# Attention softmax bound: row maximum, scaling and lift folded into one Vector instruction, with the ScalarE step and its semaphore removed

A Trainium2 kernel in raw Bass, reviewed for correctness before it was run.

## The reference

~~~python
import numpy as np
import jax
import jax.numpy as jnp
def _softmax(x, axis=-1):
    return jax.nn.softmax(x, axis=axis)
def _gelu(x):
    return jax.nn.gelu(x, approximate=True)
def _silu(x):
    return jax.nn.silu(x)
def _sigmoid(x):
    return jax.nn.sigmoid(x)
def _layernorm(x, axis=-1, eps=1e-05):
    m = jnp.mean(x, axis=axis, keepdims=True)
    v = jnp.var(x, axis=axis, keepdims=True)
    return (x - m) / jnp.sqrt(v + eps)
def _scatter_add(tgt, idx, src, axis=0):
    return tgt.at[idx].add(src)
def _segment_sum(src, seg, n):
    return jax.ops.segment_sum(src, seg, n)
kernel_name = 'mk_seq_postln_d1_jaxref_r4_bf6818'
def setup_inputs(seed: int=0):
    np.random.seed(seed)
    _w = jnp.asarray
    def _L0_attn_setup():
        import jax, jax.numpy as jnp
        import numpy as np
        DIM = 256
        HEADS = 16
        HEAD_DIM = DIM // HEADS
        SCALE = HEAD_DIM ** (-0.5)
        def apply_rope(x, theta=10000.0):
            n, d = (x.shape[2], x.shape[3])
            seq = jnp.arange(n, dtype=jnp.float32)
            inv = 1.0 / theta ** (jnp.arange(0, d, 2, dtype=jnp.float32) / d)
            freqs = seq[:, None] * inv[None, :]
            cos = jnp.cos(freqs)[None, None]
            sin = jnp.sin(freqs)[None, None]
            x1, x2 = jnp.split(x, 2, axis=-1)
            return jnp.concatenate([x1 * cos - x2 * sin, x1 * sin + x2 * cos], axis=-1)
        key = jax.random.key(seed)
        ks = jax.random.split(key, 7)
        s = DIM ** (-0.5)
        return {'x': jax.random.normal(ks[0], (2, 512, DIM), dtype=jnp.float32), 'Wqkv': jax.random.normal(ks[1], (3 * DIM, DIM), dtype=jnp.float32) * s, 'bqkv': jax.random.normal(ks[2], (3 * DIM,), dtype=jnp.float32) * 0.02, 'Wpre': jax.random.normal(ks[3], (HEADS, HEADS), dtype=jnp.float32) * HEADS ** (-0.5), 'Wpost': jax.random.normal(ks[4], (HEADS, HEADS), dtype=jnp.float32) * HEADS ** (-0.5), 'Wout': jax.random.normal(ks[5], (DIM, DIM), dtype=jnp.float32) * s, 'bout': jax.random.normal(ks[6], (DIM,), dtype=jnp.float32) * 0.02}
    _L0_attn_in = _L0_attn_setup()
    def _L0_ffn_setup():
        import jax, jax.numpy as jnp
        import numpy as np
        LN_EPS = 1e-05
        NORM_EPS = 1e-12
        def _layernorm(x, gamma, beta):
            mu = x.mean(axis=-1, keepdims=True)
            var = ((x - mu) ** 2).mean(axis=-1, keepdims=True)
            return (x - mu) * jax.lax.rsqrt(var + LN_EPS) * gamma + beta
        def _l2norm(x, axis):
            n = jnp.sqrt((x ** 2).sum(axis=axis, keepdims=True))
            return x / jnp.maximum(n, NORM_EPS)
        key = jax.random.key(seed)
        ks = jax.random.split(key, 4)
        B, N, D, E, S, H = (64, 64, 256, 16, 16, 64)
        x = jax.random.normal(ks[0], (B, N, D), dtype=jnp.float32)
        mu = jax.random.normal(ks[1], (D, E, S), dtype=jnp.float32) / np.sqrt(D)
        w1 = jax.random.normal(ks[2], (E, D, H), dtype=jnp.float32) * np.sqrt(2.0 / D)
        w2 = jax.random.normal(ks[3], (E, H, D), dtype=jnp.float32) * np.sqrt(2.0 / (H + D))
        return {'x': x, 'ln_gamma': jnp.ones((D,), jnp.float32), 'ln_beta': jnp.zeros((D,), jnp.float32), 'mu': mu, 'scale': jnp.ones((1,), jnp.float32), 'w1': w1, 'b1': jnp.zeros((E, H), jnp.float32), 'w2': w2, 'b2': jnp.zeros((E, D), jnp.float32)}
    _L0_ffn_in = _L0_ffn_setup()
    _d = {'L0_attn_x': _L0_attn_in['x'], 'L0_attn_Wqkv': _L0_attn_in['Wqkv'], 'L0_attn_bqkv': _L0_attn_in['bqkv'], 'L0_attn_Wpre': _L0_attn_in['Wpre'], 'L0_attn_Wpost': _L0_attn_in['Wpost'], 'L0_attn_Wout': _L0_attn_in['Wout'], 'L0_attn_bout': _L0_attn_in['bout'], 'L0_ffn_ln_gamma': _L0_ffn_in['ln_gamma'], 'L0_ffn_ln_beta': _L0_ffn_in['ln_beta'], 'L0_ffn_mu': _L0_ffn_in['mu'], 'L0_ffn_scale': _L0_ffn_in['scale'], 'L0_ffn_w1': _L0_ffn_in['w1'], 'L0_ffn_b1': _L0_ffn_in['b1'], 'L0_ffn_w2': _L0_ffn_in['w2'], 'L0_ffn_b2': _L0_ffn_in['b2']}
    _x0 = _d['L0_attn_x']
    _d['L0_attn_x'] = jax.random.normal(jax.random.fold_in(jax.random.key(seed), 1), (4, 2048, 256), dtype=_x0.dtype)
    del _x0
    return _d
def reference(L0_attn_x, L0_attn_Wqkv, L0_attn_bqkv, L0_attn_Wpre, L0_attn_Wpost, L0_attn_Wout, L0_attn_bout, L0_ffn_ln_gamma, L0_ffn_ln_beta, L0_ffn_mu, L0_ffn_scale, L0_ffn_w1, L0_ffn_b1, L0_ffn_w2, L0_ffn_b2):
    def _L0_attn_ref(x, Wqkv, bqkv, Wpre, Wpost, Wout, bout):
        import jax, jax.numpy as jnp
        import numpy as np
        DIM = 256
        HEADS = 16
        HEAD_DIM = DIM // HEADS
        SCALE = HEAD_DIM ** (-0.5)
        def apply_rope(x, theta=10000.0):
            n, d = (x.shape[2], x.shape[3])
            seq = jnp.arange(n, dtype=jnp.float32)
            inv = 1.0 / theta ** (jnp.arange(0, d, 2, dtype=jnp.float32) / d)
            freqs = seq[:, None] * inv[None, :]
            cos = jnp.cos(freqs)[None, None]
            sin = jnp.sin(freqs)[None, None]
            x1, x2 = jnp.split(x, 2, axis=-1)
            return jnp.concatenate([x1 * cos - x2 * sin, x1 * sin + x2 * cos], axis=-1)
        b, n, _ = x.shape
        qkv = x @ Wqkv.T + bqkv
        q, k, v = jnp.split(qkv, 3, axis=-1)
        reshape = lambda t: t.reshape(b, n, HEADS, HEAD_DIM).transpose(0, 2, 1, 3)
        q, k, v = (reshape(q), reshape(k), reshape(v))
        q = apply_rope(q)
        k = apply_rope(k)
        logits = jnp.einsum('bhid,bhjd->bhij', q, k) * SCALE
        logits = jnp.einsum('bhij,gh->bgij', logits, Wpre)
        attn = jax.nn.softmax(logits, axis=-1)
        attn = jnp.einsum('bhij,gh->bgij', attn, Wpost)
        out = jnp.einsum('bhij,bhjd->bhid', attn, v)
        out = out.transpose(0, 2, 1, 3).reshape(b, n, DIM)
        return out @ Wout.T + bout
    def _L0_ffn_ref(x, ln_gamma, ln_beta, mu, scale, w1, b1, w2, b2):
        import jax, jax.numpy as jnp
        import numpy as np
        LN_EPS = 1e-05
        NORM_EPS = 1e-12
        def _layernorm(x, gamma, beta):
            mu = x.mean(axis=-1, keepdims=True)
            var = ((x - mu) ** 2).mean(axis=-1, keepdims=True)
            return (x - mu) * jax.lax.rsqrt(var + LN_EPS) * gamma + beta
        def _l2norm(x, axis):
            n = jnp.sqrt((x ** 2).sum(axis=axis, keepdims=True))
            return x / jnp.maximum(n, NORM_EPS)
        B, N, D = x.shape
        _, E, S = mu.shape
        xn = _layernorm(x, ln_gamma, ln_beta)
        x_unit = _l2norm(xn, axis=-1)
        mu_unit = _l2norm(mu, axis=0)
        logits = jnp.einsum('bnd,des->bnes', x_unit * scale, mu_unit)
        dispatch = jax.nn.softmax(logits, axis=1)
        combine = jax.nn.softmax(logits.reshape(B, N, E * S), axis=-1).reshape(B, N, E, S)
        slot_in = jnp.einsum('bnd,bnes->besd', xn, dispatch)
        h = jax.nn.gelu(jnp.einsum('besd,edh->besh', slot_in, w1) + b1[None, :, None, :], approximate=False)
        slot_out = jnp.einsum('besh,ehd->besd', h, w2) + b2[None, :, None, :]
        out = jnp.einsum('besd,bnes->bnd', slot_out, combine)
        return out
    x = L0_attn_x
    x = _layernorm(x + _L0_attn_ref(x, L0_attn_Wqkv, L0_attn_bqkv, L0_attn_Wpre, L0_attn_Wpost, L0_attn_Wout, L0_attn_bout), axis=-1)
    x = _layernorm(x + _L0_ffn_ref(x, L0_ffn_ln_gamma, L0_ffn_ln_beta, L0_ffn_mu, L0_ffn_scale, L0_ffn_w1, L0_ffn_b1, L0_ffn_w2, L0_ffn_b2), axis=-1)
    return x
_drawn_inputs = setup_inputs
def setup_inputs(seed=0):
    import zlib
    import numpy as np
    out = dict(_drawn_inputs(seed))
    spreads = {'L0_ffn_ln_gamma': (1.0, 0.6),
     'L0_ffn_ln_beta': (0.0, 0.726),
     'L0_ffn_b1': (0.0, 0.8),
     'L0_ffn_b2': (0.0, 0.318)}
    factors = {'L0_attn_bqkv': 3.563,
     'L0_attn_bout': 2.7,
     'L0_ffn_mu': 8.0,
     'L0_ffn_w1': 4.74,
     'L0_ffn_w2': 3.887}
    for name, (base, spread) in spreads.items():
        noise = np.random.default_rng([zlib.crc32(name.encode()), seed]).standard_normal(out[name].shape)
        drawn = base * np.exp(spread * noise) if base else spread * noise
        out[name] = jnp.asarray(drawn.astype(out[name].dtype))
    for name, factor in factors.items():
        out[name] = (out[name] * factor).astype(out[name].dtype)
    return out
~~~

## The kernel before

This version passed the check below.

Parts that the change does not touch are left out, as marked.

~~~python
from contextlib import ExitStack
import math
import concourse.bass as bass
from concourse import mybir
import numpy as np
F32 = mybir.dt.float32
F32R = mybir.dt.float32r
F16 = mybir.dt.float16
I32 = mybir.dt.int32
ALU = mybir.AluOpType
ACT = mybir.ActivationFunctionType
X = mybir.AxisListType.X
P = 128
B, N, DIM = 4, 2048, 256
H, HD = 16, 16
HALF = HD // 2
KT = DIM // P
QI = P // H
HQ = QI // 2
HP = P // 2
TI = 16
NIT = N // (TI * QI)
TG = 8
GI = TG * QI
JT = N // P
NC = 4
CW = N // NC
NP = NC // 2
KQ = 2 * KT
JC = JT // NC
JH = JT // 2
LC = 3
NL = LC * CW
N2 = N // 2
GQ = H // 4
E, S, HID = 16, 16, 64
ES = E * S
EP = E // 2
PSCALE = 1024.0
LIFT = 14
RLIFT = 24
MDROP = PSCALE * 2.0 ** -RLIFT
ASCALE, KSCALE = 256.0, 16.0
SSCALE = 1.0 / (ASCALE * KSCALE)
LN_EPS = 1e-5
NORM_EPS2 = 1e-24
MAGIC = 1597463007.0
LOW = -3.0e38
NEWTON = 3
FIRST = dict(bias=1, y=4, residual=10, root1=(11, 4))
LATER = dict(norm=2, root2=(3, 4), turn_u=5, logits=6, keep=10, weigh=10, combine=10, turn_c=11)
LATER_END = dict(norm=2, root2=(3, 2), turn_u=6, logits=7, keep=8, weigh=8, combine=8, turn_c=9)
WHOLE = dict(bias=1, y=4, residual=5, root1=(6, 2), norm=11, root2=(12, 2), turn_u=13, logits=14, keep=15,
# ... lines 54 to 60 left out
def seq_layer(nc, x, xT, wqk, wv, bqk, bv, wpre, wpost, imask, wout, bout, gamma, beta, mu, scale,
              w1, b1, w2, b2, cos_t, sin_t, ident_d, out):
    ctx = ExitStack()
    with ctx:
        def sb(name, shape, dt=F32):
            return ctx.enter_context(nc.sbuf_tensor(name, shape, dt))
        def sem(name):
            return ctx.enter_context(nc.semaphore(name))
        d_x1 = nc.dram_tensor("d_x1", (B, NIT, P, DIM), F32).ap()
        d_xn = nc.dram_tensor("d_xn", (B, NIT, P, DIM), F32).ap()
        d_lg = nc.dram_tensor("d_lg", (B, NIT, P, ES), F32).ap()
        d_ct = nc.dram_tensor("d_ct", (B, NIT, P, KT, P), F32).ap()
        big = sb("big", [P, JT * H * GI])
        PT = big[:, :].bitcast(F16).rearrange("p (j g s i) -> p j g s i", j=JT, g=H, s=2)
        KH = sb("KH", [P, KQ, NP, CW], F16)
        KL = sb("KL", [P, KQ, NP, CW], F16)
        V = sb("V", [P, JT, H, 2, HD], F16)
        Q = sb("Q", [P, KT, N])
        AX = sb("AX", [P, TG, KQ, 2, P], F16)
# ... lines 80 to 88 left out
        wpost_s = sb("wpost_s", [P, H])
        imask_s = sb("imask_s", [P, QI])
        bqk_s = sb("bqk_s", [P, 6])
        bv_s = sb("bv_s", [P, DIM])
        wout_s = sb("wout_s", [P, GQ, DIM])
        bout_s = sb("bout_s", [P, DIM])
        gamma_s = sb("gamma_s", [P, DIM])
        beta_s = sb("beta_s", [P, DIM])
        scale_s = sb("scale_s", [P, 1])
        mu_s = sb("mu_s", [P, KT, ES])
        ident = sb("ident", [P, P])
        ones = sb("ones", [P, P])
        top = sb("top", [P, 2, 2])
        nb = sb("nb", [P, 2, 2])
        sums = sb("sums", [P, 2, 2])
        nm = sb("nm", [P, 2])
        ff = sb("ff", [P, 2, 2])
        ws = sb("ws", [P, 2, 2])
        rc = sb("rc", [P, 2])
        tot = sb("tot", [P, 2])
        rr = sb("rr", [P, 2, 2])
        rp = sb("rp", [P, 2, HP])
        ot = sb("ot", [P, GQ, P])
        xr = sb("xr", [P, DIM])
        xb = sb("xb", [P, DIM])
# ... lines 114 to 155 left out
        XN = part(JT * (DIM + 1)).rearrange("p (r d) -> p r d", r=JT)
        LG = pr[:, :, :].rearrange("p a n -> p (a n)").rearrange("p (r e) -> p r e", r=JT)
        CT = part(JT * ES).rearrange("p (r e) -> p r e", r=JT)
        MB = part(ES)
# ... lines 160 to 162 left out
        SO = part(KT * DIM).rearrange("p (k d) -> p k d", k=KT)
        HB = part(EP * S).rearrange("p (a s) -> p a s", a=EP)
# ... lines 165 to 172 left out
        psS = ctx.enter_context(nc.psum_tensor("psS", [P, NC, CW], F32))
        psP = ctx.enter_context(nc.psum_tensor("psP", [P, 2, CW], F32))
        psO = ctx.enter_context(nc.psum_tensor("psO", [P, CW], F32))
        psM = ctx.enter_context(nc.psum_tensor("psM", [P, CW], F32))
# ... lines 177 to 185 left out
        s_v = sem("s_v")
        s_vc = sem("s_vc")
        s_vh = sem("s_vh")
        s_vl = sem("s_vl")
        s_rk = sem("s_rk")
        s_kh = sem("s_kh")
        s_rq = sem("s_rq")
        s_er = sem("s_er")
        s_kp = sem("s_kp")
        s_A = sem("s_A")
        s_ax = [sem(f"s_ax{k}") for k in range(TG)]
        s_S = sem("s_S")
        s_mx = sem("s_mx")
        s_exp = sem("s_exp")
        s_nb = sem("s_nb")
        s_nm = sem("s_nm")
        s_ws = sem("s_ws")
        s_f = sem("s_f")
        s_tot = sem("s_tot")
        s_rec = sem("s_rec")
        s_r0 = sem("s_r0")
        s_rh = sem("s_rh")
        s_rp = sem("s_rp")
        s_rl = sem("s_rl")
        s_ph = sem("s_ph")
# ... lines 211 to 231 left out
        s_nrm = sem("s_nrm")
        s_E = sem("s_E")
        s_C = sem("s_C")
        s_CT = sem("s_CT")
        s_CTc = sem("s_CTc")
        s_st = sem("s_st")
        s_ld = sem("s_ld")
        s_ldc = sem("s_ldc")
        s_mp = sem("s_mp")
        s_md = sem("s_md")
        s_ma = sem("s_ma")
        s_out = sem("s_out")
        FROM_ONE = [s_A, s_nb, s_nm, s_ws, s_f, s_tot, s_rec, s_r0, s_rp, s_rh, s_rl, s_pl, s_plg, s_D, s_F, s_y, s_mx, s_exp, s_ph,
                    s_mh, s_ml, s_oc, s_CTc, s_t1, s_xb, s_st, s_nw, s_out, s_er]
        block = ctx.enter_context(nc.Block())
        wpost_2 = wpost.rearrange("(p two) g -> p two g", two=2)[:, 0, :]
        imask_2 = imask.rearrange("(p two) i -> p two i", two=2)[:, 0, :]
        CONSTS = [(wpre_s[:, :], wpre), (wpost_s[0:HP, :], wpost_2), (wpost_s[HP:P, :], wpost_2),
                  (imask_s[0:HP, :], imask_2), (imask_s[HP:P, :], imask_2), (bqk_s[:, 0:4], bqk),
                  (bqk_s[0:HP, 4:6], bqk[HP:P, 2:4]), (bqk_s[HP:P, 4:6], bqk[0:HP, 2:4]),
                  (bv_s[:, :], bv), (wout_s[:, :, :], wout), (bout_s[:, :], bout),
                  (gamma_s[:, :], gamma), (beta_s[:, :], beta), (scale_s[:, :], scale),
                  (mu_s[:, :, :], mu), (ident[:, :], ident_d)]
        def apart(e):
            e.sem_inc(s_carry, 1)
# ... lines 257 to 260 left out
        LEAD = TG - 1
        NW_DMA = 8 * 16
        NW = 8 * NEWTON + 1
        MP_MAXT, MP_MB, MP_SLOTS = 1, 2, 3
        MP_SIT, MP_H, MP_SO = 4, 5, 6
        MP = 6 + JT
        MD_CM, MD_DG = 1, 2
        MD_MB = 3
        MD_SUB = 4
        MD_REC, MD_SI, MD_SIT, MD_HB, MD_HZ, MD_SO = 9, 10, 11, 12, 13, 14
        MD_ROW = MD_SO
        MD_OUT = MD_ROW + 2 * JT + 1 + 3 + 4 * NEWTON
        MD = MD_OUT + 4
        MA = 6
        @block.sync
        def _(sp):
# ... lines 277 to 294 left out
            for b in range(B):
# ... lines 296 to 299 left out
                def row_load(r):
                    R = b * NIT + r
                    sp.wait_ge(s_xb, R + 1)
                    sp.dma_start(xr[:, :], x[b][r]).then_inc(s_xr, 16)
                def store_normed(r):
                    R = b * NIT + r
# ... lines 306 to 309 left out
                def store_routed(r):
                    R = b * NIT + r
# ... lines 312 to 315 left out
                def exchange(it, t):
                    T = (b * NIT + it) * TI + t
                    k8 = t % TG
                    sp.wait_ge(s_A, T * 4 + 4 + 1)
                    for half in range(2):
                        mine, other = slice(half * HP, (half + 1) * HP), slice((1 - half) * HP, (2 - half) * HP)
# ... lines 322 to 338 left out
                last = NIT - 1
                sp.wait_ge(s_A, tiles * 4 + 1)
                sp.dma_start(w1_s, w1).then_inc(s_ld, 16)
                sp.dma_start(w2_s, w2).then_inc(s_ld, 16)
                sp.wait_ge(s_st, (b + 1) * (64 * NIT) - 64 + 1)
                sp.wait_ge(s_pl, tiles * 2 + 1)
                sp.wait_ge(s_plg, tiles + 1)
                sp.dma_start(LG[:, 0:last, :], d_lg[b][0:last].rearrange("r p e -> p r e")).then_inc(s_ld, 16)
                sp.wait_ge(s_F, (b + 1) * (2 * NIT * NC) + NC)
                sp.dma_start(XN[:, 0:last, 0:DIM], d_xn[b][0:last].rearrange("r p d -> p r d")).then_inc(s_ld, 16)
                sp.dma_start(b1_s, b1).then_inc(s_ld, 16)
# ... lines 350 to 352 left out
                R = b * NIT + last
# ... lines 354 to 373 left out
        def _(g):
# ... lines 375 to 379 left out
            with g.Fori(0, B) as b:
                for c in range(NC):
# ... lines 382 to 395 left out
                    g.wait_ge(s_rq, base + 5)
                    g.tensor_tensor(Q[:, 1, n], tc, td, ALU.add).then_inc(s_rq, 1)
                g.wait_ge(s_rq, b * (6 * NC) + 6 * NC)
                g.wait_ge(s_kp, (b + 1) * (4 * NC))
                apart(g)
                def mixq(it, t, fresh):
                    T = (b * NIT + it) * TI + t
                    if not fresh:
                        g.wait_ge(s_S, T * 2 - (TG - 1) * 2)
                    g.wait_ge(s_A, T * 4 + 1)
                    for h in range(2):
                        i0 = it * (TI * QI) + (t * QI + h * HQ)
                        v = at[:, :, h * HP:(h + 1) * HP].rearrange("p k (g i) -> p k g i", g=H)
                        apart(g)
                        g.tensor_tensor(v, Q[:, :, bass.ds(i0, HQ)].unsqueeze(2).broadcast_to([P, KT, H, HQ]),
                                        wpre_q[:, :].unsqueeze(1).unsqueeze(3).broadcast_to([P, KT, H, HQ]),
                                        ALU.mult).then_inc(s_A, 1)
                def mixq_high(it, t):
                    T = (b * NIT + it) * TI + t
                    g.wait_ge(s_A, T * 4 + 2 + 1)
                    apart(g)
                    g.tensor_copy(AX[:, t % TG, 0:KT, 0, :], at[:, :, :]).then_inc(s_A, 1)
                def mixq_low(it, t):
                    T = (b * NIT + it) * TI + t
                    g.wait_ge(s_A, T * 4 + 3 + 1)
                    g.tensor_tensor(AX[:, t % TG, 0:KT, 1, :], at[:, :, :], AX[:, t % TG, 0:KT, 0, :],
                                    ALU.subtract).then_inc(s_A, 1)
                def add_bias(r):
                    R = b * NIT + r
                    g.wait_ge(s_xr, R * 16 + 16)
                    g.wait_ge(s_t1, R + 1)
                    g.tensor_tensor(xb[:, :], xr[:, :], bout_s[:, :], ALU.add).then_inc(s_xb, 1)
                def newton(r, n0, n1, v, y, z, last):
                    R = b * NIT + r
                    for n in range(n0, n1):
# ... lines 431 to 438 left out
                        elif m == 2:
                            apart(g)
                            g.tensor_scalar(z, z, -0.5, 1.5, ALU.mult, ALU.add).then_inc(s_nw, 1)
                        else:
                            g.tensor_tensor(y, y, z, ALU.mult).then_inc(s_nw, 1)
# ... lines 444 to 466 left out
                def low(T, t, early):
                    g.wait_ge(s_ph, T * 2 + 2 + 1)
                    if not early:
                        g.wait_ge(s_D, (T - 1) * 2 + 1)
                    g.tensor_tensor(pl[:, t % 2, NL:N], pr[:, t % 2, NL:N], ph[:, t % 2, NL:N],
                                    ALU.subtract).then_inc(s_plg, 1)
                def lower_bound(T, t):
                    p = t % 2
                    g.wait_ge(s_nb, T * 2 + 2 + 1)
                    apart(g)
                    g.tensor_scalar(nm[:, p:p + 1], nb[:, p, 0:1], nb[:, p, 1:2], None, ALU.min).then_inc(s_nm, 1)
                def total(T, t):
                    p = t % 2
                    g.wait_ge(s_exp, T * 2 + 2 + 1)
                    g.wait_ge(s_f, T + 1 + 1)
                    g.tensor_tensor(ws[:, p, :], sums[:, p, :], ff[:, p, :], ALU.mult).then_inc(s_ws, 1)
                    g.wait_ge(s_ws, T + 1 + 1)
                    g.tensor_tensor(tot[:, p:p + 1], ws[:, p, 0:1], ws[:, p, 1:2], ALU.add).then_inc(s_tot, 1)
                def weights(T, t):
                    p = t % 2
                    g.wait_ge(s_rec, T + 1 + 1)
                    g.tensor_tensor(rr[:, p, :], ff[:, p, :], rc[:, p:p + 1].broadcast_to([P, 2]), ALU.mult)\
                     .then_inc(s_r0, 1)
                def post(T, t):
                    g.wait_ge(s_r0, T + 1 + 1)
                    g.wait_ge(s_rl, T + 1)
                    apart(g)
                    g.tensor_tensor(rp[:, :, :], rt[:, :].unsqueeze(1).broadcast_to([P, 2, HP]),
                                    rr[:, t % 2, :].unsqueeze(2).broadcast_to([P, 2, HP]), ALU.mult).then_inc(s_rp, 1)
                def post_high(T, t, early):
                    g.wait_ge(s_rp, T + 1 + 1)
                    if not early:
                        g.wait_ge(s_D, (T - 3) * 2 + 1)
                    apart(g)
                    g.tensor_copy(rh[:, t % 4, :, :], rp[:, :, :]).then_inc(s_rh, 1)
                def post_low(T, t):
                    g.wait_ge(s_rh, T + 1 + 1)
                    g.tensor_tensor(rl[:, t % 4, :, :], rp[:, :, :], rh[:, t % 4, :, :],
                                    ALU.subtract).then_inc(s_rl, 1)
                def slot(it, t, first, live=True):
                    T = (b * NIT + it) * TI + t
# ... lines 508 to 548 left out
        def _(a):
            barrier(a, 1)
            with a.Fori(0, B) as b:
                for c in range(NC):
                    if c >= 2:
                        a.wait_ge(s_rq, b * (6 * NC) + 6 * (c - 1))
                    for f in range(2):
                        a.wait_ge(s_q, b * (2 * NC) + 2 * c + f + 1)
                        a.activation(raw[c % 2][:, f, :], psS[:, f, :], ACT.Identity,
                                     bias=bqk_s[:, f:f + 1]).then_inc(s_raw, 1)
                    if c == 0:
                        a.wait_ge(s_out, b * 64 + 1)
                    for h in range(2):
                        n_v = b * (2 * NC) + 2 * c + h
                        a.wait_ge(s_vc, n_v + 1)
                        a.activation(V[:, JC * c + 2 * h:JC * c + 2 * h + 2, :, 0, :], vb[h], ACT.Copy).then_inc(s_vh, 1)
                    for k, kr in enumerate((kr0, kr1)):
                        a.wait_ge(s_rk, b * (4 * NC) + 4 * c + 1 + k)
                        a.activation(KH[:, c % 2 * KT + k, c // 2, :], kr, ACT.Copy,
                                     scale=KSCALE).then_inc(s_kh, 1)
                def bound(T, t, h):
                    p = t % 2
                    a.wait_ge(s_mx, T * 2 + h + 1 + 1)
                    a.activation(nb[:, p, h:h + 1], top[:, p, h:h + 1], ACT.Copy, bias=LIFT * math.log(2.0),
                                 scale=-SSCALE).then_inc(s_nb, 1)
                def exps(T, t, h, early):
                    p = t % 2
                    a.wait_ge(s_nb, T * 2 + h + 1 + 1)
                    if not early:
                        a.wait_ge(s_pl, (T - 2) * 2 + h + 1 + 1)
                        if h == 0:
                            a.wait_ge(s_tot, T - 2 + 1 + 1)
                        else:
                            a.wait_ge(s_plg, T - 2 + 1 + 1)
                    a.activation(pr[:, p, h * N2:(h + 1) * N2], psS[:, 2 * h:2 * h + 2, :].rearrange("p c n -> p (c n)"),
                                 ACT.Exp, bias=nb[:, p, h:h + 1], scale=SSCALE,
                                 accum_out=sums[:, p, h:h + 1]).then_inc(s_exp, 1)
                def factor(T, t, early):
                    p = t % 2
                    a.wait_ge(s_nm, T + 1 + 1)
                    if not early:
                        a.wait_ge(s_r0, T - 2 + 1 + 1)
                    a.activation(ff[:, p, :], nb[:, p, :], ACT.Exp, bias=nm[:, p:p + 1], scale=-1.0).then_inc(s_f, 1)
                def mixed_high(T, t, c, Gd):
                    hf, ih = c // 2, c % 2
                    a.wait_ge(s_D, T * 2 + hf + 1 + 1)
                    if t % TG == 0:
                        a.wait_ge(s_F, Gd * NC + 2 * hf + 2)
                    i0 = (t % TG) * QI + ih * HQ
                    a.activation(PT[:, hf * JH:(hf + 1) * JH, :, 0, i0:i0 + HQ],
                                 psP[:, ih, :].rearrange("p (j g i) -> p j g i", j=JH, g=H),
                                 ACT.Copy, scale=MDROP).then_inc(s_mh, 1)
                def highs(T, t, h, early):
                    cs = slice(h * N2, (h + 1) * N2)
                    a.wait_ge(s_exp, T * 2 + h + 1 + 1)
                    if not early:
                        a.wait_ge(s_D, (T - 2) * 2 + h + 1 + 1)
                    a.activation(ph[:, t % 2, cs], pr[:, t % 2, cs], ACT.Copy).then_inc(s_ph, 1)
                def turn(r):
                    R = b * NIT + r
                    a.wait_ge(s_xuT, R + 1)
                    a.activation(xuT[:, :, :], psM[:, 0:DIM].rearrange("p (k n) -> p k n", k=KT),
                                 ACT.Copy).then_inc(s_xuTc, 1)
                def weigh(r):
                    R = b * NIT + r
                    a.wait_ge(s_nrm, R + 1)
                    a.activation(ew[:, :], lg[:, :], ACT.Exp, bias=nrm[:, 0:1], scale=1.0,
                                 accum_out=es_[:, 0:1]).then_inc(s_E, 1)
                def store_c(r):
                    R = b * NIT + r
                    a.wait_ge(s_CT, R + 1)
                    a.activation(cT[:, :, :], psM[:, 0:ES].rearrange("p (k n) -> p k n", k=KT),
                                 ACT.Copy).then_inc(s_CTc, 1)
                def slot(it, t, first, live=True):
                    T = (b * NIT + it) * TI + t
                    G = (b * NIT + it) * 2
                    early = first and t < 2
                    def mixed(c):
                        if not (first and t < 2):
                            mixed_high(T - 2, (t - 2) % TI, c, G + (t - 2) // TG)
                    mixed(0)
                    mixed(1)
                    if live:
                        bound(T, t, 0)
                        exps(T, t, 0, early)
                        highs(T, t, 0, early)
                    for r, at in in_work(it):
                        if t == at.get("weigh"):
                            weigh(r)
                    mixed(2)
                    mixed(3)
                    if live:
                        bound(T, t, 1)
                        exps(T, t, 1, early)
                        highs(T, t, 1, early)
                        factor(T, t, early)
                    for r, at in in_work(it):
                        if t == at.get("turn_u"):
                            turn(r)
                        if t == at.get("turn_c"):
                            store_c(r)
                for it in range(NIT):
                    for t in range(TI):
                        slot(it, t, it == 0)
                slot(NIT, 0, False, False)
# ... lines 654 to 658 left out
                    a.wait_ge(s_md, b * MD + MD_SUB + q + 1)
                    v = LG[:, 4 * q:4 * q + 4, :]
                    a.activation(v, v, ACT.Exp).then_inc(s_ma, 1)
                a.wait_ge(s_md, b * MD + MD_HZ)
                for e2 in range(2):
                    rows = slice(e2 * HID, (e2 + 1) * HID)
                    a.activation(HDg[rows, :, e2 * S:(e2 + 1) * S], HB[rows, :, :], ACT.Gelu)\
                        .then_inc(s_ma, 1)
                a.wait_ge(s_md, b * MD + MD_OUT)
        @block.vector
        def _(v):
            v.wait_ge(s_const, 16 * len(CONSTS))
            v.tensor_scalar(wout_s[:, :, :], wout_s[:, :, :], 1.0 / PSCALE, None, ALU.mult).then_inc(s_setup, 1)
            v.wait_ge(s_setup, 2)
            v.tensor_scalar(wpre_q[:, :], wpre_s[:, :], ASCALE * float(HD) ** -0.5, None, ALU.mult).then_inc(s_setup, 1)
            v.tensor_tensor(rt[:, :].rearrange("p (g i) -> p g i", g=H),
                            wpost_s[:, :].unsqueeze(2).broadcast_to([P, H, HQ]),
                            imask_s[:, 0:QI:2].unsqueeze(1).broadcast_to([P, H, HQ]), ALU.mult).then_inc(s_setup, 1)
            v.wait_ge(s_setup, 4)
            v.tensor_scalar(rt[:, :], rt[:, :], 2.0 ** RLIFT, None, ALU.mult).then_inc(s_setup, 1)
            v.wait_ge(s_setup, 5)
            v.sem_inc(s_setup, 1)
            sq = big[:, 0:KT * ES].rearrange("p (k e) -> p k e", k=KT)
            mv_, my, mz, mi = (big[:, 1024 + 256 * k:1280 + 256 * k] for k in range(4))
            mi = mi.bitcast(I32)
            v.tensor_tensor(sq, mu_s[:, :, :], mu_s[:, :, :], ALU.mult).then_inc(s_setup, 1)
            v.wait_ge(s_setup, 8)
            v.tensor_scalar(mv_, psM[:, 0:ES], NORM_EPS2, None, ALU.max).then_inc(s_setup, 1)
            n = 9
            def link(ins):
# ... lines 689 to 702 left out
            with v.Fori(0, B) as b:
                v.memset(colmax[:, :], LOW).then_inc(s_dv, 1)
                for c in range(NC):
                    v.wait_ge(s_w, b * NW_DMA + NW_DMA)
# ... lines 707 to 709 left out
                    def rope():
                        for f, (q0, q1), bias in ((0, (kc0, ks0), b0), (1, (ks1, kc1), b1_)):
                            v.wait_ge(s_k, b * (2 * NC) + 2 * c + f + 1)
                            for dst, tab in (((q0, cosk), (q1, sink)), ((q0, sink), (q1, cosk)))[f]:
                                v.scalar_tensor_tensor(out=dst, in0=psS[:, 2 + f, :], scalar=bias, in1=tab[:, pair, :],
                                                       op0=ALU.add, op1=ALU.mult).then_inc(s_kp, 1)
                        v.wait_ge(s_kp, base + 4)
                        v.tensor_tensor(kr0, kc0, ks1, ALU.subtract).then_inc(s_rk, 1)
                        v.tensor_tensor(kr1, ks0, kc1, ALU.add).then_inc(s_rk, 1)
                    def v_bias():
                        for h in range(2):
# ... lines 721 to 724 left out
                            v.tensor_tensor(vb[h].rearrange("p j g d -> p j (g d)"),
                                            psP[:, h, :].rearrange("p (j d) -> p j d", j=2),
                                            bv_s[:, :].unsqueeze(1).broadcast_to([P, 2, DIM]),
                                            ALU.add).then_inc(s_vc, 1)
                    for work in ((v_bias, rope), (rope, v_bias))[part]:
                        work()
                    for k, kr in enumerate((kr0, kr1)):
                        v.wait_ge(s_kh, b * (2 * NC) + 2 * c + k + 1)
                        v.scalar_tensor_tensor(out=KL[:, part * KT + k, pair, :], in0=kr, scalar=KSCALE,
                                               in1=KH[:, part * KT + k, pair, :],
                                               op0=ALU.mult, op1=ALU.subtract).then_inc(s_rk, 1)
                    for h in range(2):
                        n_v = b * (2 * NC) + 2 * c + h
                        vh, vl = (V[:, JC * c + 2 * h:JC * c + 2 * h + 2, :, s_, :] for s_ in range(2))
                        v.wait_ge(s_vh, n_v + 1)
                        v.tensor_tensor(vl, vb[h], vh, ALU.subtract).then_inc(s_vl, 1)
                def half_max(T, t, h):
                    v.wait_ge(s_S, T * 2 + h + 1)
                    v.tensor_reduce(top[:, t % 2, h:h + 1], psS[:, 2 * h:2 * h + 2, :].rearrange("p c n -> p (c n)"),
                                    X, ALU.max).then_inc(s_mx, 1)
                def mixed_low(T, t, c):
                    v.wait_ge(s_mh, T * NC + c + 1 + 1)
                    hf, ih = c // 2, c % 2
                    i0 = (t % TG) * QI + ih * HQ
                    js = slice(hf * JH, (hf + 1) * JH)
                    v.scalar_tensor_tensor(out=PT[:, js, :, 1, i0:i0 + HQ],
                                           in0=psP[:, ih, :].rearrange("p (j g i) -> p j g i", j=JH, g=H),
                                           scalar=MDROP, in1=PT[:, js, :, 0, i0:i0 + HQ],
                                           op0=ALU.mult, op1=ALU.subtract).then_inc(s_ml, 1)
                def out_copy(Gd, half, R, part):
                    if part == 0:
                        v.wait_ge(s_F, (Gd + 1) * NC + NC)
                        v.wait_ge(s_y, R + 1)
                    qs = slice(part * GQ // 2, (part + 1) * GQ // 2)
                    ins = v.tensor_reduce(ot[:, qs, half * GI:(half + 1) * GI],
# ... lines 760 to 762 left out
                def recip(T, t):
                    p = t % 2
                    v.wait_ge(s_tot, T + 1 + 1)
                    v.reciprocal(rc[:, p:p + 1], tot[:, p:p + 1]).then_inc(s_rec, 1)
                def low(T, t, h, early):
                    cs = (slice(0, N2), slice(N2, NL))[h]
                    v.wait_ge(s_ph, T * 2 + h + 1 + 1)
                    if not early:
                        v.wait_ge(s_D, (T - 2) * 2 + h + 1 + 1)
                    v.tensor_tensor(pl[:, t % 2, cs], pr[:, t % 2, cs], ph[:, t % 2, cs], ALU.subtract)\
                        .then_inc(s_pl, 1)
                STEPS = ("stats", "aggr", "var1", "var2", "half1", "centre", "norm2", "squares", "var3", "half2")
                DV = len(STEPS)
# ... lines 776 to 779 left out
                def residual(r):
                    R = b * NIT + r
                    v.wait_ge(s_y, R + 1 + 1)
                    v.wait_ge(s_xb, R + 1 + 1)
                    v.tensor_tensor(t1[:, :], psM[:, DIM:2 * DIM], xb[:, :], ALU.add).then_inc(s_t1, 1)
                def stats(r):
                    R = b * NIT + r
                    v.wait_ge(s_t1, R + 1 + 1)
                    done(v.bn_stats(st[:, :], t1[:, :]))
                def aggr(r):
                    R = b * NIT + r
# ... lines 791 to 793 left out
                def variances(r):
                    R = b * NIT + r
# ... lines 796 to 799 left out
                def halve1(r):
                    R = b * NIT + r
                    after(R, "var2")
                    done(v.tensor_scalar(ir[:, :], vr[:, :].bitcast(I32), 1, None, ALU.logical_shift_right))
                def seed1(r):
                    R = b * NIT + r
                    after(R, "half1")
                    v.tensor_scalar(yr[:, :].bitcast(I32), ir[:, :], -1.0, MAGIC, ALU.mult, ALU.add).then_inc(s_seed, 1)
                def centre(r):
                    done(v.scalar_tensor_tensor(out=t2[:, :], in0=t1[:, :], scalar=mv[:, 0:1], in1=gamma_s[:, :],
                                                op0=ALU.subtract, op1=ALU.mult))
                def norm1(r):
                    R = b * NIT + r
# ... lines 813 to 816 left out
                def norm2(r):
                    R = b * NIT + r
                    after(R, "centre")
                    v.scalar_tensor_tensor(out=xn[:, :], in0=t2[:, :], scalar=yr[:, 1:2], in1=beta_s[:, :],
                                           op0=ALU.mult, op1=ALU.add).then_inc(s_xn, 1)
                    v.sem_inc(s_dv, 1)
                def squares(r):
                    R = b * NIT + r
# ... lines 825 to 828 left out
                def bound(r):
                    R = b * NIT + r
                    after(R, "squares")
                    done(v.tensor_scalar(vq[:, :], tt[:, 0:1], NORM_EPS2, None, ALU.max))
                def halve2(r):
                    R = b * NIT + r
                    after(R, "var3")
                    done(v.tensor_scalar(iq[:, :], vq[:, :].bitcast(I32), 1, None, ALU.logical_shift_right))
                def seed2(r):
                    R = b * NIT + r
                    after(R, "half2")
                    v.tensor_scalar(yq[:, :].bitcast(I32), iq[:, :], -1.0, MAGIC, ALU.mult, ALU.add).then_inc(s_sq, 1)
                def keep(r):
                    R = b * NIT + r
# ... lines 843 to 845 left out
                def row_max(r):
                    R = b * NIT + r
                    v.wait_ge(s_Lc, R + 1)
                    v.tensor_reduce(nrm[:, 0:1], lg[:, :], X, ALU.max, negate=True).then_inc(s_nrm, 1)
                def column(r):
                    v.tensor_tensor(colmax[:, :], colmax[:, :], lg[:, :], ALU.max).then_inc(s_er, 1)
                def esum(r):
                    R = b * NIT + r
                    v.wait_ge(s_E, R + 1)
                    v.reciprocal(er[:, 0:1], es_[:, 0:1]).then_inc(s_er, 1)
                def combine(r):
                    R = b * NIT + r
# ... lines 858 to 898 left out
                def slot(it, t, first, live=True):
                    T = (b * NIT + it) * TI + t
# ... lines 901 to 936 left out
                v.wait_ge(s_mp, b * MP + MP_MAXT)
                v.tensor_reduce(cm, psM[:, 0:ES].rearrange("p (k n) -> p k n", k=KT), X, ALU.max).then_inc(s_md, 1)
                v.wait_ge(s_md, m0 + MD_CM)
                v.tensor_tensor(dg, ident[:, :].unsqueeze(1).broadcast_to([P, KT, P]),
                                cm.unsqueeze(2).broadcast_to([P, KT, P]), ALU.mult).then_inc(s_md, 1)
                v.wait_ge(s_mp, b * MP + MP_MB)
                v.tensor_copy(MB, psM[:, 0:ES]).then_inc(s_md, 1)
# ... lines 944 to 946 left out
                for q in range(4):
                    w = LG[:, 4 * q:4 * q + 4, :]
                    if q == 0:
                        v.memset(XN[:, :, DIM:DIM + 1], 1.0).then_inc(s_md, 1)
                    v.tensor_tensor(w, w, MB.unsqueeze(1).broadcast_to([P, 4, ES]), ALU.subtract).then_inc(s_md, 1)
                v.wait_ge(s_mp, b * MP + MP_SLOTS)
                v.reciprocal(rslot, psS[:, 0:2, DIM:DIM + 1].rearrange("p k a -> p (k a)")).then_inc(s_md, 1)
                v.wait_ge(s_md, m0 + MD_REC)
                v.tensor_tensor(si, psS[:, 0:2, 0:DIM], rslot.unsqueeze(2).broadcast_to([P, KT, DIM]),
                                ALU.mult).then_inc(s_md, 1)
                v.wait_ge(s_mp, b * MP + MP_SIT)
                v.tensor_copy(siT, psS[:, 2, :].rearrange("p (k e) -> p k e", k=KT)).then_inc(s_md, 1)
                v.wait_ge(s_mp, b * MP + MP_H)
                v.tensor_tensor(HB, psS[:, 3, 0:EP * S].rearrange("p (a s) -> p a s", a=EP),
                                b1_s.unsqueeze(2).broadcast_to([P, EP, S]), ALU.add).then_inc(s_md, 1)
                v.memset(HDg, 0.0).then_inc(s_md, 1)
                v.wait_ge(s_mp, b * MP + MP_SO)
                v.tensor_tensor(SO, psP[:, :, 0:DIM], b2_s, ALU.add).then_inc(s_md, 1)
                v.wait_ge(s_ldc, b * 32 + 32)
                for r in range(JT):
                    v.wait_ge(s_mp, b * MP + MP_SO + r + 1)
                    v.tensor_tensor(X1[:, r, :], psS[:, r % 4, 0:DIM], X1[:, r, :], ALU.add).then_inc(s_md, 1)
                    v.wait_ge(s_md, m0 + MD_ROW + 2 * r + 1)
                    v.bn_stats(sts[:, r, :], X1[:, r, :]).then_inc(s_md, 1)
# ... lines 971 to 999 left out
        def _(pe):
# ... lines 1001 to 1005 left out
            with pe.Fori(0, B) as b:
# ... lines 1007 to 1049 left out
                def scores(T, it, t, hp, fresh):
# ... lines 1051 to 1053 left out
                    if not fresh:
                        pe.wait_ge(s_exp, (T - 1) * 2 + hp + 1 + 1)
                    steps = [(s_, K_, kq) for s_, K_ in ((0, KH), (1, KH), (0, KL)) for kq in range(KQ)]
                    for n, (s_, K_, kq) in enumerate(steps):
# ... lines 1058 to 1062 left out
                def turn(T, t, hf, fresh):
                    if hf == 0:
                        pe.wait_ge(s_rl, T + 1 + 1)
                        pe.wait_ge(s_pl, T * 2 + 1 + 1)
                    else:
                        pe.wait_ge(s_pl, T * 2 + 2 + 1)
                        pe.wait_ge(s_plg, T + 1 + 1)
                    if not fresh:
                        pe.wait_ge(s_ml, T * NC + 2 * hf + 1)
                    for j in range(JH):
                        cs = slice((hf * JH + j) * P, (hf * JH + j + 1) * P)
                        for n, (p_, r_) in enumerate(((ph, rh), (ph, rl), (pl, rh))):
                            for ih in range(2):
                                rows = slice(ih * HP, (ih + 1) * HP)
                                mm = pe.matmul(psP[:, ih, j * HP:(j + 1) * HP], p_[rows, t % 2, cs],
                                               r_[rows, t % 4, hf, :], start=n == 0, stop=n == 2,
                                               tile_position=(ih * HP, 0))
                    mm.then_inc(s_D, 1)
                def output(Tn, Gd, pieces):
                    if 0 in pieces:
# ... lines 1083 to 1094 left out
                def y(r):
                    R = b * NIT + r
# ... lines 1097 to 1101 left out
                def turn_u(r):
                    R = b * NIT + r
# ... lines 1104 to 1108 left out
                def logits(r):
                    R = b * NIT + r
# ... lines 1111 to 1114 left out
                def turn_c(r):
                    R = b * NIT + r
# ... lines 1117 to 1120 left out
                def slot(it, t, first, live=True):
                    T = (b * NIT + it) * TI + t
# ... lines 1123 to 1206 left out
def _tables():
# ... lines 1208 to 1210 left out
    for f in (np.cos, np.sin):
        t = f(freqs.astype(np.float64)).astype(np.float32).T
        both.append(np.ascontiguousarray(np.tile(t, (H, 1))))
    return both
def kernel(**inputs):
# ... lines 1216 to 1226 left out
    wo = np.tile(a["attn_Wout"].T.reshape(GQ, 4, 1, HD, DIM).transpose(1, 2, 3, 0, 4), (1, 2, 1, 1, 1))
    wo = wo.reshape(P, GQ, DIM)
    arrays = dict(
# ... lines 1230 to 1234 left out
        imask=np.tile(np.eye(QI, dtype=np.float32), (H, 1)),
# ... lines 1236 to 1244 left out
    args = {k: nc.dram_tensor("in_" + k, v.shape, F32, kind="ExternalInput").ap() for k, v in arrays.items()}
    out = nc.dram_tensor("out_0", (B, NIT, P, DIM), F32, kind="ExternalOutput").ap()
# ... lines 1247 to 1250 left out
~~~

## The change

The exponent bias `nb` used to take two steps: a Vector maximum into `top`, then a ScalarE `Copy` that scaled and lifted it. The new code has Vector form `-SSCALE * (S + lift)` and take its minimum over the half row, writing `nb` directly through `accum_out`. With `lift = -LIFT*ln2/SSCALE` this equals the old `-SSCALE*max + LIFT*ln2`. It removes two small ScalarE instructions per slot; the elementwise result goes to the unused fp16 tile `spare`.

~~~diff
--- before.py
+++ after.py
@@ -97,9 +97,10 @@
         scale_s = sb("scale_s", [P, 1])
         mu_s = sb("mu_s", [P, KT, ES])
         ident = sb("ident", [P, P])
         ones = sb("ones", [P, P])
-        top = sb("top", [P, 2, 2])
+        lift = sb("lift", [P, 1])
+        spare = sb("spare", [P, N2], F16)
         nb = sb("nb", [P, 2, 2])
         sums = sb("sums", [P, 2, 2])
         nm = sb("nm", [P, 2])
         ff = sb("ff", [P, 2, 2])
@@ -194,9 +195,8 @@
         s_kp = sem("s_kp")
         s_A = sem("s_A")
         s_ax = [sem(f"s_ax{k}") for k in range(TG)]
         s_S = sem("s_S")
-        s_mx = sem("s_mx")
         s_exp = sem("s_exp")
         s_nb = sem("s_nb")
         s_nm = sem("s_nm")
         s_ws = sem("s_ws")
@@ -240,9 +240,9 @@
         s_mp = sem("s_mp")
         s_md = sem("s_md")
         s_ma = sem("s_ma")
         s_out = sem("s_out")
-        FROM_ONE = [s_A, s_nb, s_nm, s_ws, s_f, s_tot, s_rec, s_r0, s_rp, s_rh, s_rl, s_pl, s_plg, s_D, s_F, s_y, s_mx, s_exp, s_ph,
+        FROM_ONE = [s_A, s_nb, s_nm, s_ws, s_f, s_tot, s_rec, s_r0, s_rp, s_rh, s_rl, s_pl, s_plg, s_D, s_F, s_y, s_exp, s_ph,
                     s_mh, s_ml, s_oc, s_CTc, s_t1, s_xb, s_st, s_nw, s_out, s_er]
         block = ctx.enter_context(nc.Block())
         wpost_2 = wpost.rearrange("(p two) g -> p two g", two=2)[:, 0, :]
         imask_2 = imask.rearrange("(p two) i -> p two i", two=2)[:, 0, :]
@@ -565,13 +565,8 @@
                     for k, kr in enumerate((kr0, kr1)):
                         a.wait_ge(s_rk, b * (4 * NC) + 4 * c + 1 + k)
                         a.activation(KH[:, c % 2 * KT + k, c // 2, :], kr, ACT.Copy,
                                      scale=KSCALE).then_inc(s_kh, 1)
-                def bound(T, t, h):
-                    p = t % 2
-                    a.wait_ge(s_mx, T * 2 + h + 1 + 1)
-                    a.activation(nb[:, p, h:h + 1], top[:, p, h:h + 1], ACT.Copy, bias=LIFT * math.log(2.0),
-                                 scale=-SSCALE).then_inc(s_nb, 1)
                 def exps(T, t, h, early):
                     p = t % 2
                     a.wait_ge(s_nb, T * 2 + h + 1 + 1)
                     if not early:
@@ -628,18 +623,16 @@
                             mixed_high(T - 2, (t - 2) % TI, c, G + (t - 2) // TG)
                     mixed(0)
                     mixed(1)
                     if live:
-                        bound(T, t, 0)
                         exps(T, t, 0, early)
                         highs(T, t, 0, early)
                     for r, at in in_work(it):
                         if t == at.get("weigh"):
                             weigh(r)
                     mixed(2)
                     mixed(3)
                     if live:
-                        bound(T, t, 1)
                         exps(T, t, 1, early)
                         highs(T, t, 1, early)
                         factor(T, t, early)
                     for r, at in in_work(it):
@@ -667,8 +660,9 @@
                 a.wait_ge(s_md, b * MD + MD_OUT)
         @block.vector
         def _(v):
             v.wait_ge(s_const, 16 * len(CONSTS))
+            v.memset(lift[:, :], -LIFT * math.log(2.0) / SSCALE)
             v.tensor_scalar(wout_s[:, :, :], wout_s[:, :, :], 1.0 / PSCALE, None, ALU.mult).then_inc(s_setup, 1)
             v.wait_ge(s_setup, 2)
             v.tensor_scalar(wpre_q[:, :], wpre_s[:, :], ASCALE * float(HD) ** -0.5, None, ALU.mult).then_inc(s_setup, 1)
             v.tensor_tensor(rt[:, :].rearrange("p (g i) -> p g i", g=H),
@@ -739,10 +733,12 @@
                         v.wait_ge(s_vh, n_v + 1)
                         v.tensor_tensor(vl, vb[h], vh, ALU.subtract).then_inc(s_vl, 1)
                 def half_max(T, t, h):
                     v.wait_ge(s_S, T * 2 + h + 1)
-                    v.tensor_reduce(top[:, t % 2, h:h + 1], psS[:, 2 * h:2 * h + 2, :].rearrange("p c n -> p (c n)"),
-                                    X, ALU.max).then_inc(s_mx, 1)
+                    v.tensor_tensor_reduce(out=spare[:, :], in0=psS[:, 2 * h:2 * h + 2, :].rearrange("p c n -> p (c n)"),
+                                           in1=lift[:, 0:1].broadcast_to([P, N2]), scale=-SSCALE, scalar=-LOW,
+                                           op0=ALU.add, op1=ALU.min,
+                                           accum_out=nb[:, t % 2, h:h + 1]).then_inc(s_nb, 1)
                 def mixed_low(T, t, c):
                     v.wait_ge(s_mh, T * NC + c + 1 + 1)
                     hf, ih = c // 2, c % 2
                     i0 = (t % TG) * QI + ih * HQ
~~~

## The check

The check is the build for the chip, then a run in the instruction-level simulator with its race detector on. The run must end, and the outputs must be finite and agree with the reference within bounds. The ways it can end:

A. it passes
B. a data race: two accesses to the same memory (SBUF, PSUM or DRAM) that nothing orders, a PSUM bank conflict among them
C. a semaphore race: a wait that different increments can meet, or an increment or clear that is not ordered with a wait and can change what the wait sees
D. deadlock or hang: instructions wait on each other for ever, whether the build finds the cycle, the simulator stops, or the run times out
E. NaN or inf turns up in an output or on the way
F. wrong values: finite, but they differ from the reference by more than the check allows
G. a read of memory that was never written or still holds another tile's data, or an access out of bounds
H. the build refuses the kernel: no space, an operand or instruction that the hardware rules do not allow, or a check of the builder such as low-precision accumulation
I. the chip stops the program with an error

## The review, before the run

**`nb`, read after write.** Vector writes `nb[:, t % 2, h:h + 1]` and increments `s_nb`. ScalarE `exps` waits on `T * 2 + h + 1 + 1` and Pool `lower_bound` on `T * 2 + 2 + 1`. There is one increment per half, and `s_nb` keeps its starting one through `FROM_ONE`. The old `s_mx` had the same producer, base and threshold, so the counts hold for every b. For T=0: h=0 brings the value to 2 and h=1 to 3, against waits of 2, 3 and 3. `factor` still follows through `s_nm`.

**`nb`, write after read.** This ordering changed most. The writer used to share ScalarE with `exps` and `factor`; now it is Vector. `half_max(T, h)` waits on `s_S`. PE's `scores` raises that after `pe.wait_ge(s_exp, (T - 1) * 2 + hp + 1 + 1)`. On ScalarE, `exps(T-1)` follows `factor(T-2)`, which itself waited on `s_nm` from `lower_bound(T-2)`. All three readers of that parity are therefore finished. The `fresh` slot lacks the `s_exp` wait, but Vector's `s_kh` and `s_vh` waits in the QKV phase come from later ScalarE work.

**`nm`.** `lower_bound(T)` overwrites the `nm` that `factor(T-2)` reads. ScalarE's program order used to cover this through `s_nb`. The chain `s_exp(T-1)`, `s_S`, `half_max(T,1)`, `s_nb` now does.

**`psS` banks.** `exps` starts only after `s_nb`, which fires when the Vector read of the same two banks is complete. PE rewrites only after `s_exp`. No bank overlap is added.

**`lift`.** The memset has no increment, and the VectorE page warns that program order alone does not make a same-engine read after write safe. The next instruction, on `wout_s`, increments `s_setup`, and Vector then waits for 2, 4, 5 and 8. With in-order completion, those waits cover the memset long before `half_max`.

**`spare`.** Every `half_max` overwrites it and nobody reads it. This is a same-engine write after write with no wait of its own. `half_max(T,1)` waits on `s_S(T,1)`, which does not by itself prove that `half_max(T,0)` is finished. Waits in Vector's slot such as `low` (on `s_ph`, behind `exps`) or `mixed_low` may supply that, but the slot order is not shown. In-order Vector writes make the bytes harmless. This place deserves the least trust, because it depends on how the detector treats in-order writes from one engine.

**Deadlock.** Vector gains no wait and ScalarE loses `s_mx`, so no new cycle can form.

**Operands.** `in0` is `[P, 1024]` over two contiguous PSUM banks, which the old `tensor_reduce` read too. `in1` is a stride-0 SBUF broadcast of the same shape. The PSUM page allows a Vector instruction one PSUM tensor input, and there is only one here. The output is in SBUF, so the PSUM write-dtype rule does not apply. `accum_out` is fp32. Acceptance of `min` as the reducing operation is the remaining builder question.

**Space.** `spare` costs 2 KiB per partition. The visible large tensors are `big` 64 KiB, `KH`+`KL` 16, and `V`, `Q` and `AX` 16 each, which makes 128 KiB. With `pr`, `ph`, `pl`, constants and row buffers the estimate is about 190 KiB, under the roughly 208 KiB that the SBUF page calls usable.

**Numerics.** `lift` is about -39,748. `S` is 4096 times a logit of order one. `(S + lift) * -SSCALE` is then about 9.7 minus the logit, well inside fp16 range. Adding `lift` costs a rounding near 1e-6 after scaling. `nb` is only a stabiliser: `exps` and `factor` use the same stored value, so even an fp16-rounded minimum would cancel. The peak of `pr` stays near 2^14. The starting value `-LOW` is 3e38, finite and correct for a minimum. The formula needs `scale` to apply after `op0`, and the pre-division of `lift` by `SSCALE` matches that order.

Chances: A 68%, B 12%, C 1%, D 1%, E 3%, F 4%, G 1%, H 9%, I 1%.
Forecast: A

## The result

The version failed with a data race.

~~~text
RaceCondition: Single-core race (core 0)
WRITE(spare) without proper synchronization with prior op WRITE(spare) which is DVE instruction #72, but this WRITE is only synchronized with DVE instructions through #71.
Prior Instruction I-29517 : DVE TENSOR_TENSOR_REDUCE_ADD_MIN wait:S[s_S]>=R[DVE_tmp_29514] out=[dt.float16@spare_set:[[1024, 128], [1, 1024]], dt.float32@nb_set:[[4, 128], [1, 1]]] in=[dt.float32@psS_set:[[2048, 128], [1, 1024]], dt.float32@lift_set:[[1, 128], [0, 1024]], 300000000000000000000000000000000000000, -0.000244140625] isa_opcode=174 verify=True op_name=TENSOR_TENSOR_REDUCE_ADD_MIN rd1_en=True subdim=0 shape=CustomDveShape.TTSS imm2=0.0 row=1 perf_max=0 stateful=False 
Current Instruction I-29521 : DVE TENSOR_TENSOR_REDUCE_ADD_MIN wait:S[s_S]>=R[DVE_tmp_29518] out=[dt.float16@spare_set:[[1024, 128], [1, 1024]], dt.float32@nb_set+1:[[4, 128], [1, 1]]] in=[dt.float32@psS_set+1024:[[2048, 128], [1, 1024]], dt.float32@lift_set:[[1, 128], [0, 1024]], 300000000000000000000000000000000000000, -0.000244140625] isa_opcode=174 verify=True op_name=TENSOR_TENSOR_REDUCE_ADD_MIN rd1_en=True subdim=0 shape=CustomDveShape.TTSS imm2=0.0 row=1 perf_max=0 stateful=False 
~~~

## The repair

A later version passed the same check. Against the failing version:

~~~diff
--- before.py
+++ after.py
@@ -728,18 +728,20 @@
                                                in1=KH[:, part * KT + k, pair, :],
                                                op0=ALU.mult, op1=ALU.subtract).then_inc(s_rk, 1)
                     for h in range(2):
                         n_v = b * (2 * NC) + 2 * c + h
                         vh, vl = (V[:, JC * c + 2 * h:JC * c + 2 * h + 2, :, s_, :] for s_ in range(2))
                         v.wait_ge(s_vh, n_v + 1)
                         v.tensor_tensor(vl, vb[h], vh, ALU.subtract).then_inc(s_vl, 1)
                 def half_max(T, t, h):
                     v.wait_ge(s_S, T * 2 + h + 1)
+                    v.wait_ge(s_nb, T * 2 + h + 1)
+                    apart(v)
                     v.tensor_tensor_reduce(out=spare[:, :], in0=psS[:, 2 * h:2 * h + 2, :].rearrange("p c n -> p (c n)"),
                                            in1=lift[:, 0:1].broadcast_to([P, N2]), scale=-SSCALE, scalar=-LOW,
                                            op0=ALU.add, op1=ALU.min,
                                            accum_out=nb[:, t % 2, h:h + 1]).then_inc(s_nb, 1)
                 def mixed_low(T, t, c):
                     v.wait_ge(s_mh, T * NC + c + 1 + 1)
                     hf, ih = c // 2, c % 2
                     i0 = (t % TG) * QI + ih * HQ
                     js = slice(hf * JH, (hf + 1) * JH)
~~~

## Why

The change gives every `half_max` a full-width output, `out=spare[:, :]`, in one `[P, N2]` tile with no slot per half or per parity. Both halves of every slot therefore write the same 1024 fp16 elements in each partition. The old `tensor_reduce` wrote only `top[:, t % 2, h:h + 1]`, so two consecutive maxima never touched the same bytes.

The tool's two instructions are this pair. The first reads `psS_set` and writes `nb_set`, which is p = 0, h = 0. The second reads `psS_set+1024` and writes `nb_set+1`, which is p = 0, h = 1. Both have `spare_set:[[1024, 128], [1, 1024]]` as output.

The only wait shown on the second instruction is on `s_S`, from `v.wait_ge(s_S, T * 2 + h + 1)`. PE raises that semaphore. In the printed part of `scores`, PE waits for `s_exp` at `(T - 1) * 2 + hp + 1 + 1`, and for nothing of that kind in a fresh slot. That value speaks for the exponentials of slot T-1. It reaches back to `half_max` of slot T-1, never to `half_max(T, 0)`.

The completion of `half_max(T, 0)` is published on `s_nb`. ScalarE and Pool wait on `s_nb`, but in the printed code Vector did not. So at the second write Vector has knowledge of its own instructions "through #71", while the first write is "#72". The detector did not accept program order on one engine as ordering here, and it reports the write after write.

In the instruction names, the register `DVE_tmp_29518` follows directly on I-29517. This suggests that no Vector work lay between the two calls. The Vector slot itself is left out, so which trip of the loops it was is not counted here.

In the repair, `v.wait_ge(s_nb, T * 2 + h + 1)` supplies the missing order. `s_nb` starts at one because it is in `FROM_ONE`, and each `half_max` adds one. Before `half_max(T, h)` there have been T*2 + h of them, so the threshold is reached exactly when all of them have completed. For T = 0, h = 0 the threshold is 1, met from the start. For h = 1 it is 2, met only by the first half. Beyond the starting one, only earlier Vector instructions feed this wait, so it adds no cycle.

The wait is a true ordering, since the increment is attached to the writing instruction. Yet what it orders is two writes to a tile that nobody reads. It makes the program well ordered without changing any value.

The other added line, `apart(v)`, increments `s_carry`. No run shows the version without it, so whether the new wait needs it is not settled. Nothing was changed around `lift`, its memset or the operand forms, and the repaired version passed. Those had no part in the failure.

A tile per half might also do, at 2 KiB more per partition. The next write to the same half comes after `s_S`, `s_exp` and `s_nb` of the slot before it. The fresh slots would need their own check. Not run.

## On a chip

No harm from this race is to be expected on a chip: in the code `spare` is written by `half_max` only and read by nothing, so the order in which its bytes land cannot reach an output, and each half's `nb` goes to its own column. This rests on the code; no chip run is shown.

## The review in hindsight

The review found the cause and chose another letter. It called `spare` the place that "deserves the least trust" and wrote that the wait on `s_S(T,1)` "does not by itself prove that `half_max(T,0)` is finished". It still gave B 12%.

Two steps led away. The first was "Waits in Vector's slot such as `low` (on `s_ph`, behind `exps`) or `mixed_low` may supply that". The Vector slot order is left out, so the review could not settle it. An unclosed doubt was counted as probably closed.

The second was "In-order Vector writes make the bytes harmless". That is right about the values, but the check includes a race detector; the review named that dependence in its next sentence and still weighed it low. The printed Vector setup pointed the other way: `rt` is written by a `tensor_tensor` and then rewritten in place only after `v.wait_ge(s_setup, 4)`. Vector order is not relied on there, although that rewrite also reads. `half_max` had no such wait on its own `s_nb`.

The counts for `nb`, the `psS` handoff and `lift` were right, and the builder question that the review left open, the `min` reduction, came out as accepted. The failing run reached a `half_max` with h = 1, and the repaired version passed with all of them unchanged.

## What to carry to other kernels

When an instruction is replaced by one that also needs a full-size output, treat the discard tile as a real buffer: list each pair of writes to it and name the wait or explicit drain that orders them, on the same engine too. A wait on another engine's semaphore speaks for an earlier instruction of the own engine only if that semaphore's chain runs back to that instruction's completion, directly or through the completion of a later compute instruction or drain of the own engine. That no one reads the bytes speaks for the values, but does not answer a race check.
